# A change to a kernel

A Trainium2 kernel in Tile for eight cores. Each change is traced through the code before it is run; then its result is given, and at the end why.

## The inputs

From the reference program:

~~~python
kernel_name = 'mk_decoder_postln_d1_seqx_r8_69216d'
~~~

The reference program's inputs, by name, type and shape, before any split over the cores:

~~~text
x: bfloat16 [2, 256, 256]
ctx_2048: bfloat16 [2, 512, 256]
L0_attn_W_q: bfloat16 [256, 256]
L0_attn_W_kv: bfloat16 [256, 256]
L0_attn_W_o: bfloat16 [256, 256]
L0_xattn_wq: bfloat16 [256, 2048]
L0_xattn_wk: bfloat16 [256, 512]
L0_xattn_wv: bfloat16 [256, 512]
L0_xattn_wo: bfloat16 [2048, 256]
L0_xattn_wk_ctx: bfloat16 [256, 512]
L0_xattn_wv_ctx: bfloat16 [256, 512]
L0_xattn_q_norm_w: bfloat16 [128]
L0_xattn_k_norm_w: bfloat16 [128]
L0_ffn_w_gate: bfloat16 [1024, 256]
L0_ffn_w_up: bfloat16 [1024, 256]
L0_ffn_w_down: bfloat16 [256, 1024]
~~~

## The kernel

This version passes the check below. Lines that stand in the diff are not repeated here, as marked.

~~~python
import numpy as np
import ml_dtypes
from concourse import mybir
import concourse.bass as bass
BF = mybir.dt.bfloat16
F32 = mybir.dt.float32
U16 = mybir.dt.uint16
I32 = mybir.dt.int32
AF = mybir.ActivationFunctionType
ALU = mybir.AluOpType
AX = mybir.AxisListType
GROUPS = [list(range(8))]
NEG = -1.0e30
SAFE = 60.0
def input_shard_spec():
    g = ("core_a", "core_b")
    r = ("core_a", "core_b", "hbm")
    return {
        "x": ("hbm", None, None),
        "ctx_2048": ("hbm", None, None),
        "L0_xattn_wq": (None, g),
        "L0_xattn_wk": (None, g),
        "L0_xattn_wv": (None, g),
        "L0_xattn_wk_ctx": (None, g),
        "L0_xattn_wv_ctx": (None, g),
        "L0_xattn_wo": (g, None),
        "L0_ffn_w_gate": (r, None),
        "L0_ffn_w_up": (r, None),
        "L0_ffn_w_down": (None, r),
    }
def _tables():
    n = np.arange(16)
    ang = 2 * np.pi * np.outer(np.arange(8), n) / 16
    cos, sin, alt = np.cos(ang), np.sin(ang), (-1.0) ** n
    ua = np.sqrt(2) / 4 * cos
    ua[0] = 0.25
    ub = -np.sqrt(2) / 4 * sin
    ub[0] = alt / 4
    g1 = cos / 16
    g2 = -cos / 16
    g2[0] = alt / 16
    g3 = -sin / 16
    ft = np.zeros((128, 192))
    gd = np.zeros((2, 128, 128))
    bo = np.zeros((128, 128))
    for h in range(8):
        c = slice(16 * h, 16 * h + 16)
        fa = slice(8 * h, 8 * h + 8)
        fb = slice(64 + 8 * h, 72 + 8 * h)
        ft[c, fa] = ua.T
        ft[c, fb] = ub.T
        ft[c, 128 + 8 * h:136 + 8 * h] = ua.T
        gd[0, fa, c], gd[0, fb, c] = g1, g2
        gd[1, fa, c], gd[1, fb, c] = g3, g3
        for u in (fa, fb):
            for w in (fa, fb):
                bo[u, w] = 1
    ident = np.eye(128)
    ones = np.ones((128, 128))
    tri = np.triu(ones)
    c1 = np.concatenate([ident, ft], 1)
    cen = np.eye(256) - 1.0 / 256
    cen = cen.reshape(2, 128, 256).transpose(1, 0, 2).reshape(128, 512)
    c1b = np.concatenate([tri, ones, bo, gd[0].T, gd[1].T], 1)
    inv = 1.0 / 10000.0 ** (np.arange(0, 128, 2) / 128)
    fr = np.outer(inv, np.arange(256))
    cs = np.concatenate([np.cos(fr)] * 2, 0)
    sn = np.concatenate([np.sin(fr), -np.sin(fr)], 0)
# ... lines 69 to 110 stand in the diff
    d1, d1b, dc, d2 = (nc.inline_tensor(t, name=f"tab{i}") for i, t in enumerate(_tables()))
    V, S, G, T = nc.vector, nc.scalar, nc.gpsimd, nc.tensor
    ET = mybir.EngineType
    ORDERED = {ET.PE, ET.Activation, ET.DVE}
    I = ins
    with tc.sbuf_pool(name="sb", bufs=1) as sb, tc.sbuf_pool(name="rot", bufs=3) as rot, \
            tc.psum_pool(name="pa", bufs=4) as pa, tc.psum_pool(name="pc", bufs=2) as pcl, tc.psum_pool(name="psc", bufs=2) as psc:
        def st(shape, dt, name):
            return sb.tile(shape, dt, name=name)
        def A(shape, dt, name):
            return pa.tile(shape, dt, name=name, tag="a")
        def C(shape, dt, name):
            return pcl.tile(shape, dt, name=name, tag="c")
        def Q(shape, dt, name):
            return psc.tile(shape, dt, name=name, tag="s")
        def load(eng, shape, src, name):
            t = st(shape, BF, name)
            eng.dma_start(out=t[:], in_=src)
            return t
        kp = lambda ap: ap.rearrange("(k p) d -> p k d", p=128)
        S.preload_act_table_set("natural_log_exp_and_others")
        x_nat = load(nc.sync, [128, 2, 256], kp(I["x"][0]), "x_nat")
        c1 = load(nc.scalar, [128, 320], d1[:, :], "c1")
        wq0 = load(nc.sync, [128, 2, 256], kp(I["L0_attn_W_q"][:, :]), "wq0")
        wkv0 = load(nc.scalar, [128, 2, 256], kp(I["L0_attn_W_kv"][:, :]), "wkv0")
        c1b = load(nc.sync, [128, 640], d1b[:, :], "c1b")
        ctx = load(nc.gpsimd, [128, 4, 256], kp(I["ctx_2048"][0]), "ctx")
        wo0 = load(nc.sync, [128, 2, 256], kp(I["L0_attn_W_o"][:, :]), "wo0")
        cen = load(nc.sync, [128, 512], dc[:, :], "cen")
        wkvc = st([128, 2, 256], BF, "wkvc")
        nc.sync.dma_start(out=wkvc[:, :, 0:128], in_=kp(I["L0_xattn_wk_ctx"][:, :]))
        nc.sync.dma_start(out=wkvc[:, :, 128:256], in_=kp(I["L0_xattn_wv_ctx"][:, :]))
# ... lines 143 to 149 stand in the diff
        nc.sync.dma_start(out=wkv[:, :, 128:256], in_=kp(I["L0_xattn_wv"][:, :]))
        wffn = st([128, 768], BF, "wffn")
        nc.sync.dma_start(out=wffn[:, 0:256], in_=I["L0_ffn_w_gate"][:, :])
        nc.sync.dma_start(out=wffn[:, 256:512], in_=I["L0_ffn_w_up"][:, :])
        nc.sync.dma_start(out=wffn[:, 512:768].rearrange("p (k c) -> p k c", k=2), in_=kp(I["L0_ffn_w_down"][:, :]))
        wo = load(nc.gpsimd, [128, 4, 256], kp(I["L0_xattn_wo"][:, :]), "wo")
        ident = c1[:, 0:128]
        ft = c1[:, 128:320]
        tri = c1b[:, 0:128]
        ones = c1b[:, 128:256]
        bones = c1b[:, 256:384]
        gm = (c1b[:, 384:512], c1b[:, 512:640])
        cenv = cen[:].rearrange("p (k c) -> p k c", k=2)
        cosT = c2[:, 0:256]
        sinT = c2[:, 256:512]
        maskT = c2[:, 512:640]
# ... lines 166 to 171 stand in the diff
        V.memset(eps6[:], 1e-6)
        va = st([128, 6, 129], BF, "va")
        V.memset(va[:, :, 128:129], 1.0)
        def rsqrt(dst, src, tag, bias=None, scale=1.0, mid=F32):
            l = rot.tile(list(dst.shape), mid, name=f"ln{tag}")
            if bias is None:
                S.activation(out=l[:], in_=src, func=AF.Ln, scale=scale)
            else:
                S.activation(out=l[:], in_=src, func=AF.Ln, bias=bias[0:dst.shape[0], :], scale=scale)
            return S.activation(out=dst, in_=l[:], func=AF.Exp, scale=-0.5)
        tok = lambda t: slice(t * 128, (t + 1) * 128)
        front = tc.manual_schedule(engines=ORDERED)
        front.__enter__()
        xT_p = A([128, 2, 256], BF, "xT_p")
        for k in range(2):
            for t in range(2):
                T.transpose(xT_p[:, k, tok(t)], x_nat[:, t, k * 128:(k + 1) * 128], ident)
        xT = st([128, 2, 256], BF, "xT")
        V.tensor_copy(out=xT[:], in_=xT_p[:])
        wpq = st([128, 2, 256], BF, "wpq")
        wq_p = A([128, 2, 256], F32, "wpq_p")
        for m in range(2):
            for k in range(2):
                T.matmul(wq_p[:, m, k * 128:(k + 1) * 128], lhsT=wq0[:, k, m * 128:(m + 1) * 128], rhs=ft[:, 0:128], start=True, stop=True)
        S.copy(out=wpq[:], in_=wq_p[:])
        wpk = st([128, 2, 384], BF, "wpk")
        for m in range(2):
            w_p = A([128, 384], F32, "wpk_p")
            for k in range(2):
                T.matmul(w_p[:, k * 192:(k + 1) * 192], lhsT=wkv0[:, k, m * 128:(m + 1) * 128], rhs=ft, start=True, stop=True)
            V.tensor_copy(out=wpk[:, m, :], in_=w_p[:])
        kvh = st([128, 2, 2, 192], BF, "kvh")
        ssk = st([128, 2, 2, 8], F32, "ssk")
        rsk1 = st([128, 2, 2, 8], F32, "rsk1")
        rsT = st([128, 2, 256], BF, "rsT")
# ... lines 207 to 233 stand in the diff
                                in1=rsk1[:, t, k].unsqueeze(1).unsqueeze(3).broadcast_to([128, 3, 8, 8]), op=ALU.mult)
            V.tensor_tensor(out=q1T[:, t], in0=q1_p[t][:], in1=rsT[:, t].rearrange("p (o t) -> p o t", o=2), op=ALU.mult)
        def s1_scan(t):
            kc = Q([128, 2, 2, 128], F32, "kc_p")
            for j in range(2):
                for k in range(2):
                    c = slice(j * 64, j * 64 + 128)
                    if t == 0:
                        T.matmul(kc[:, j, k, :], lhsT=kvh[:, 0, k, c], rhs=tri, start=True, stop=True)
# ... lines 243 to 249 stand in the diff
        def s1_res(t):
            p = A([128, 2, 128], F32, "xc_p")
            xc_p[t] = p
            for o in range(2):
                for k in range(2):
                    T.matmul(p[:, o, :], lhsT=cenv[:, k, o * 128:(o + 1) * 128], rhs=xT[:, k, tok(t)], start=(o == 0 and k == 0), stop=False)
        def s1_out(t):
            p = xc_p[t]
            for o in range(2):
# ... lines 259 to 264 stand in the diff
            for o in range(2):
# ... lines 266 to 296 stand in the diff
            wc = C([128, 2], F32, "wc_p")
            for j in range(2):
                T.matmul(wc[:, j:j + 1], lhsT=nw[0:1, j, :], rhs=ident[0:1, 0:1], start=True, stop=True)
            V.tensor_copy(out=wcol[:, 0:2], in_=wc[:])
# ... lines 301 to 324 stand in the diff
            V.tensor_reduce(out=wm[:], in_=nw[:], axis=AX.X, op=ALU.max, apply_absolute_value=True)
            bound = st([1, 1], F32, "bound")
            V.tensor_tensor(out=bound[:], in0=wm[:, 0:1], in1=wm[:, 1:2], op=ALU.mult)
            V.tensor_scalar(out=flag[:], in0=bound[:], scalar1=float(128.0 ** 0.5), scalar2=SAFE, op0=ALU.mult, op1=ALU.is_gt)
# ... lines 329 to 379 stand in the diff
            sT = Q([128, 4, 128], F32, "sT")
            diag = c == 4 + t
# ... lines 382 to 388 stand in the diff
            for h in range(4):
                T.matmul(ob[t][h // 2][:, h % 2, :], lhsT=pT[t][:, c, h, :], rhs=va[:, c, :], start=(c == 0 and h % 2 == 0), stop=(c == 4 + t and h % 2 == 1))
        def finish(t):
            on = rot.tile([128, 4, 128], BF, name="on")
            op = C([128, 4, 128], BF, "oT_p")
            rl = rot.tile([128, 2, 2], F32, name="rl")
            for g in (1, 0):
                V.reciprocal(out=rl[:, g, :], in_=ob[t][g][:, :, 128])
            V.tensor_tensor(out=on[:, 0:2, :], in0=ob[t][0][:, :, 0:128], in1=rl[:, 0, :].unsqueeze(2).broadcast_to([128, 2, 128]), op=ALU.mult)
            for h in (2, 3):
                S.activation(out=on[:, h, :], in_=ob[t][1][:, h - 2, 0:128], func=AF.Copy, scale=rl[:, 1, h - 2:h - 1])
            for h in range(4):
                T.transpose(op[:, h, :], on[:, h, :], ident)
            V.tensor_copy(out=oT[:, :, tok(t)], in_=op[:])
        send = st([128, 8, 2, 32], BF, "send")
        pp = {}
        def wo_res(t):
            pp[t] = C([128, 2, 128], F32, "wo_p")
            for o in range(2):
                T.matmul(pp[t][:, o, :], lhsT=qident, rhs=x1T[:, o, tok(t)], start=o == 0, stop=False)
        def wo_out(t):
            for o in range(2):
# ... lines 411 to 418 stand in the diff
                    V.tensor_copy(out=dst, in_=src)
        wfq = st([128, 768], BF, "wfq")
        wsend = st([128, 768], BF, "wsend")
        wall = st([128, 8, 768], BF, "wall")
        def share_weights():
# ... lines 424 to 430 stand in the diff
            V.tensor_scalar(out=wsend[:, 512:768], in0=wt[:, 512:768], scalar1=wd[:], scalar2=None, op0=ALU.add)
# ... lines 432 to 491 stand in the diff
            cc.remote_dma_broadcast_einops(wall[:], wsend[:], remote_sem=recv, repeat="R p f -> S p R f")
            cc.wait_inc(recv, 16, acquire=[wall[:]])
        _, (unsafe,) = nc.values_load_multi_w_load_instructions(
            flag[:], engines=[ET.PE, ET.Activation, ET.DVE, ET.Pool, ET.SP],
# ... lines 496 to 506 stand in the diff
            for t in range(2):
                nk = 5 + t
                for h in range(4):
                    sc0 = Q([128, 512], F32, "sc0")
                    sc1 = Q([128, 256], F32, "sc1")
                    q = qT[:, t, h, :]
                    T.matmul(sc0[:], lhsT=q, rhs=kn[:, 0:512], start=True, stop=True)
                    n1 = (nk - 4) * 128
                    T.matmul(sc1[:, 0:n1], lhsT=q, rhs=kn[:, 512:nk * 128], start=True, stop=False)
                    T.matmul(sc1[:, n1 - 128:n1], lhsT=ident, rhs=mask, start=False, stop=True)
                    m2 = rot.tile([128, 2], F32, name="m2")
                    V.tensor_reduce(out=m2[:, 0:1], in_=sc0[:], axis=AX.X, op=ALU.max)
                    V.tensor_reduce(out=m2[:, 1:2], in_=sc1[:, 0:n1], axis=AX.X, op=ALU.max)
                    nm = rot.tile([128, 1], F32, name="nm")
                    V.tensor_reduce(out=nm[:], in_=m2[:], axis=AX.X, op=ALU.max, negate=True)
                    pr = rot.tile([128, 768], BF, name="pr")
                    l2 = rot.tile([128, 2], F32, name="l2")
                    S.activation(out=pr[:, 0:512], in_=sc0[:], func=AF.Exp, bias=nm[:], accum_out=l2[:, 0:1])
                    S.activation(out=pr[:, 512:512 + n1], in_=sc1[:, 0:n1], func=AF.Exp, bias=nm[:], accum_out=l2[:, 1:2])
                    ll = rot.tile([128, 1], F32, name="ll")
                    V.tensor_reduce(out=ll[:], in_=l2[:], axis=AX.X, op=ALU.add)
                    rl = rot.tile([128, 1], F32, name="rl2")
                    V.reciprocal(out=rl[:], in_=ll[:])
                    V.tensor_scalar(out=pr[:, 0:nk * 128], in0=pr[:, 0:nk * 128], scalar1=rl[:], scalar2=None, op0=ALU.mult)
                    ptp = C([128, 768], BF, "pT_p")
                    for c in range(nk):
                        T.transpose(ptp[:, c * 128:(c + 1) * 128], pr[:, c * 128:(c + 1) * 128], ident)
                    p2 = rot.tile([128, 768], BF, name="p2")
                    V.tensor_copy(out=p2[:, 0:nk * 128], in_=ptp[:, 0:nk * 128])
                    op = A([128, 128], F32, "o2_p")
                    for c in range(nk):
                        T.matmul(op[:], lhsT=va[:, c, 0:128], rhs=p2[:, c * 128:(c + 1) * 128], start=c == 0, stop=c == nk - 1)
                    S.copy(out=oT[:, h, tok(t)], in_=op[:])
            for t in range(2):
                wo_res(t)
                wo_out(t)
        got = st([128, 2, 8, 32], BF, "got")
        with tc.collective(replica_groups=GROUPS, shared_outs=[got[:]], sems=1) as cc:
            (recv,) = cc.sems
            cc.remote_dma_broadcast_einops(got[:], send[:], remote_sem=recv, rearrange="R p S o j -> S p o R j")
# ... lines 547 to 608 stand in the diff
~~~

## The check

Each version is built for the chip and then run in the instruction-level simulator with its race detector on. The run must end, and the outputs must be finite and agree with the reference within bounds. A version can fail by a data race, a semaphore race, a deadlock, NaN or inf, wrong values, a read of memory that it has not written, or a refusal by the build. The simulator fills memory that was never written with NaN and refuses most reads of bytes that still belong to an earlier tile. Tile gives a tile its slot at its first write; tiles of one tag take their slots in the order in which the code first writes them, while other ready work may be reordered; a deadlock over slots is found when the kernel is built.

## Change 1, to the kernel above

~~~diff
--- before.py
+++ after.py
@@ -69,42 +69,46 @@
     i = np.arange(128)
     maskT = np.where(i[:, None] > i[None, :], NEG, 0.0)
     perm = np.roll(ident, 64, axis=0)
-    c2 = np.concatenate([cs, sn, maskT, maskT.T, 0.25 * ident, perm], 1)
+    blk = np.zeros((128, 128))
+    for q in range(128):
+        blk[(q % 4) * 32 + q // 4, q] = 1
+    c2 = np.concatenate([cs, sn, maskT, maskT.T, 0.25 * ident, perm, blk], 1)
     bf = ml_dtypes.bfloat16
     return c1.astype(bf), c1b.astype(bf), cen.astype(bf), c2.astype(bf)
-def _quant(nc, pool, parts, mfrac, maxn, bcast_eng, tag):
+def _quant(nc, pool, x, o, nr, mfrac, maxn, tag, spread, eng=None, am=None):
     v = nc.vector
+    eng = eng or v
     kk = 1.5 * 2.0 ** 7 * 2.0 ** -mfrac
     lim = maxn / 4
-    st = []
-    for n, (x, o) in enumerate(parts):
-        P, w = x.shape
-        nb = w // 32
-        mk = lambda s, nm: pool.tile(s, BF, name=f"{nm}{tag}{n}")
-        st.append(dict(x=x.rearrange("p (b c) -> p b c", c=32), o=o.rearrange("p (b c) -> p b c", c=32),
-                       am=mk([P, nb], "am"), pw=mk([P, nb], "pw"), iv=mk([P, nb], "iv"),
-                       xn=mk([P, nb, 32], "xn"), ex=mk([P, nb, 32], "ex"), t=mk([P, nb, 32], "tq"),
-                       bc=lambda z, P=P, nb=nb: z[:].unsqueeze(2).broadcast_to([P, nb, 32])))
-    for s in st:
-        v.tensor_reduce(out=s["am"][:], in_=s["x"], axis=AX.X, op=ALU.max, apply_absolute_value=True)
-    for s in st:
-        v.tensor_scalar(out=s["pw"][:].bitcast(U16), in0=s["am"][:].bitcast(U16), scalar1=0x7F80, scalar2=None, op0=ALU.bitwise_and)
-    for s in st:
-        v.tensor_scalar(out=s["iv"][:].bitcast(U16), in0=s["pw"][:].bitcast(U16), scalar1=-1.0, scalar2=float(0x7F00), op0=ALU.mult, op1=ALU.add)
-    for s in st:
-        bcast_eng.tensor_tensor(out=s["xn"][:], in0=s["x"], in1=s["bc"](s["iv"]), op=ALU.mult)
-    for s in st:
-        v.tensor_scalar(out=s["xn"][:], in0=s["xn"][:], scalar1=lim, scalar2=-lim, op0=ALU.min, op1=ALU.max)
-    for s in st:
-        v.tensor_scalar(out=s["ex"][:].bitcast(U16), in0=s["xn"][:].bitcast(U16), scalar1=0x7F80, scalar2=None, op0=ALU.bitwise_and)
-    for s in st:
-        v.tensor_scalar(out=s["ex"][:], in0=s["ex"][:], scalar1=0.25, scalar2=kk, op0=ALU.max, op1=ALU.mult)
-    for s in st:
-        v.tensor_tensor(out=s["t"][:], in0=s["xn"][:], in1=s["ex"][:], op=ALU.add)
-    for s in st:
-        v.tensor_tensor(out=s["t"][:], in0=s["t"][:], in1=s["ex"][:], op=ALU.subtract)
-    for s in st:
-        bcast_eng.tensor_tensor(out=s["o"], in0=s["t"][:], in1=s["bc"](s["pw"]), op=ALU.mult)
+    P, w = x.shape
+    mk = lambda s, nm: pool.tile(s, BF, name=f"{nm}{tag}")
+    cb = lambda z: z.rearrange("p (r c b) -> p r c b", r=nr, b=4)
+    bc = lambda z: z.rearrange("p (r b c) -> p r b c", r=nr, b=4)
+    blocks = lambda z: cb(z).rearrange("p r c b -> p r b c") if spread else bc(z)
+    if am is None:
+        am = mk([P, nr, 4], "am")
+        first = lambda: v.tensor_reduce(out=am[:], in_=blocks(x), axis=AX.X, op=ALU.max, apply_absolute_value=True)
+    else:
+        first = None
+    pw, iv, xn, ex, t = mk([P, nr, 4], "pw"), mk([P, nr, 4], "iv"), mk([P, w], "xn"), mk([P, w], "ex"), mk([P, w], "tq")
+    def scaled(dst, src, z, dst_spread):
+        if spread:
+            return eng.tensor_tensor(out=cb(dst), in0=cb(src), in1=z[:].unsqueeze(2).broadcast_to([P, nr, 32, 4]), op=ALU.mult)
+        d = cb(dst).rearrange("p r c b -> p r b c") if dst_spread else bc(dst)
+        return eng.tensor_tensor(out=d, in0=bc(src), in1=z[:].unsqueeze(3).broadcast_to([P, nr, 4, 32]), op=ALU.mult)
+    u = lambda z: z[:].bitcast(U16)
+    return dict(
+        am=first,
+        pw=lambda: v.tensor_scalar(out=u(pw), in0=u(am), scalar1=0x7F80, scalar2=None, op0=ALU.bitwise_and),
+        iv=lambda: v.tensor_scalar(out=u(iv), in0=u(pw), scalar1=-1.0, scalar2=float(0x7F00), op0=ALU.mult, op1=ALU.add),
+        xn=lambda: scaled(xn[:], x, iv, False),
+        cl=lambda: v.tensor_scalar(out=xn[:], in0=xn[:], scalar1=lim, scalar2=-lim, op0=ALU.min, op1=ALU.max),
+        mk=lambda: v.tensor_scalar(out=u(ex), in0=u(xn), scalar1=0x7F80, scalar2=None, op0=ALU.bitwise_and),
+        mx=lambda: v.tensor_scalar(out=ex[:], in0=ex[:], scalar1=0.25, scalar2=kk, op0=ALU.max, op1=ALU.mult),
+        ad=lambda: v.tensor_tensor(out=t[:], in0=xn[:], in1=ex[:], op=ALU.add),
+        sb=lambda: v.tensor_tensor(out=t[:], in0=t[:], in1=ex[:], op=ALU.subtract),
+        ou=lambda: scaled(o, t[:], pw, True),
+    )
 def kernel(tc, ins, outs):
     nc = tc.nc
     out = outs[0]
@@ -143,7 +147,7 @@
         nw = st([1, 2, 128], BF, "nw")
         nc.sync.dma_start(out=nw[:, 0, :], in_=I["L0_xattn_q_norm_w"][:].partition_broadcast(1))
         nc.sync.dma_start(out=nw[:, 1, :], in_=I["L0_xattn_k_norm_w"][:].partition_broadcast(1))
-        c2 = load(nc.sync, [128, 1024], d2[:, :], "c2")
+        c2 = load(nc.sync, [128, 1152], d2[:, :], "c2")
         wq = load(nc.gpsimd, [128, 2, 512], kp(I["L0_xattn_wq"][:, :]), "wq")
         wkv = st([128, 2, 256], BF, "wkv")
         nc.sync.dma_start(out=wkv[:, :, 0:128], in_=kp(I["L0_xattn_wk"][:, :]))
@@ -166,6 +170,7 @@
         mask = c2[:, 640:768]
         qident = c2[:, 768:896]
         perm = c2[:, 896:1024]
+        blk = c2[:, 1024:1152]
         eps5 = st([128, 1], F32, "eps5")
         V.memset(eps5[:], 1e-5)
         eps6 = st([128, 1], F32, "eps6")
@@ -207,27 +212,33 @@
         q1T = st([128, 2, 2, 128], BF, "q1T")
         prod = st([128, 2, 2, 2, 128], BF, "prod")
         q1_p, kv_p, ssT_p = [], [], []
-        def s1_proj(t):
+        def s1_q(t):
             p = A([128, 2, 128], F32, "q1_p")
             q1_p.append(p)
             for o in range(2):
                 for k in range(2):
                     T.matmul(p[:, o, :], lhsT=wpq[:, k, o * 128:(o + 1) * 128], rhs=xT[:, k, tok(t)], start=k == 0, stop=k == 1)
+        def s1_kv(t):
             p = A([128, 2, 192], F32, "kv1_p")
             kv_p.append(p)
             for k in range(2):
                 T.matmul(p[:], lhsT=xT[:, k, tok(t)], rhs=wpk[:, k, :], start=k == 0, stop=k == 1)
+        def s1_sq(t):
             sqT = rot.tile([128, 256], BF, name="sqT")
             S.activation(out=sqT[:], in_=q1_p[t][:].rearrange("p o t -> p (o t)"), func=AF.Square)
             sq = rot.tile([128, 2, 128], F32, name="sq")
-            S.activation(out=sq[:], in_=p[:, :, 0:128], func=AF.Square)
+            S.activation(out=sq[:], in_=kv_p[t][:, :, 0:128], func=AF.Square)
+            s1_sqs[t] = sq
             ss = Q([128, 256], F32, "ssT_p")
             ssT_p.append(ss)
             T.matmul(ss[:], lhsT=bones, rhs=sqT[:], start=True, stop=True)
-            V.tensor_reduce(out=ssk[:, t], in_=sq[:].rearrange("p k (a h c) -> p k h a c", a=2, h=8), axis=AX.XY, op=ALU.add)
-        def s1_norm(t):
+        s1_sqs = {}
+        def s1_red(t):
+            V.tensor_reduce(out=ssk[:, t], in_=s1_sqs[t][:].rearrange("p k (a h c) -> p k h a c", a=2, h=8), axis=AX.XY, op=ALU.add)
+        def s1_rs(t):
             rsqrt(rsk1[:, t], ssk[:, t], "s1")
             rsqrt(rsT[:, t], ssT_p[t][:], "qT")
+        def s1_norm(t):
             for k in range(2):
                 V.tensor_tensor(out=kvh[:, t, k].rearrange("p (a h c) -> p a h c", a=3, h=8),
                                 in0=kv_p[t][:, k].rearrange("p (a h c) -> p a h c", a=3, h=8),
@@ -243,7 +254,10 @@
                     else:
                         T.matmul(kc[:, j, k, :], lhsT=kvh[:, 0, k, c], rhs=ones, start=True, stop=False)
                         T.matmul(kc[:, j, k, :], lhsT=kvh[:, 1, k, c], rhs=tri, start=False, stop=True)
-            V.tensor_tensor(out=prod[:, t], in0=kc[:], in1=q1T[:, t].unsqueeze(1).broadcast_to([128, 2, 2, 128]), op=ALU.mult)
+            kcs[t] = kc
+        kcs = {}
+        def s1_prod(t):
+            V.tensor_tensor(out=prod[:, t], in0=kcs[t][:], in1=q1T[:, t].unsqueeze(1).broadcast_to([128, 2, 2, 128]), op=ALU.mult)
         x1T = st([128, 2, 256], BF, "x1T")
         mm = st([128, 2, 2, 256], BF, "mm")
         xc_p = {}
@@ -259,6 +273,8 @@
                 for j in range(2):
                     for k in range(2):
                         T.matmul(p[:, o, :], lhsT=mm[:, j, k, o * 128:(o + 1) * 128], rhs=prod[:, t, j, k, :], start=False, stop=(o == 1 and j == 1 and k == 1))
+        def s1_var(t):
+            p = xc_p[t]
             sq = rot.tile([128, 2, 128], BF, name="sqx")
             S.activation(out=sq[:], in_=p[:], func=AF.Square)
             v = Q([128, 128], F32, "var_p")
@@ -266,31 +282,36 @@
                 T.matmul(v[:], lhsT=ones, rhs=sq[:, o, :], start=o == 0, stop=o == 1)
             rstd = rot.tile([128, 128], F32, name="rstd1")
             rsqrt(rstd[:], v[:], "x1", bias=eps5, scale=1.0 / 256)
+            rstd1[t] = rstd
+        rstd1 = {}
+        def s1_apply(t):
+            p, rstd = xc_p[t], rstd1[t]
             V.tensor_tensor(out=x1T[:, :, tok(t)], in0=p[:], in1=rstd[:].unsqueeze(1).broadcast_to([128, 2, 128]), op=ALU.mult)
-        def mix():
+        woT = st([128, 2, 256], BF, "woT")
+        def mix1():
             woT_p = C([128, 2, 256], F32, "woT_p")
             for k in range(2):
                 for o in range(2):
                     T.matmul(woT_p[:, k, :], lhsT=wo0[:, o, k * 128:(k + 1) * 128], rhs=cenv[:, o, :], start=o == 0, stop=o == 1)
-            woT = st([128, 2, 256], BF, "woT")
-            S.copy(out=woT[:], in_=woT_p[:])
+            V.tensor_copy(out=woT[:], in_=woT_p[:])
+        def mix2():
             for j in range(2):
                 m_p = C([128, 2, 256], F32, "mm_p")
                 for k in range(2):
                     T.matmul(m_p[:, k, :], lhsT=gm[j], rhs=woT[:, k, :], start=True, stop=True)
-                if j:
-                    V.tensor_copy(out=mm[:, j], in_=m_p[:])
-                else:
-                    S.copy(out=mm[:, j], in_=m_p[:])
+                S.copy(out=mm[:, j], in_=m_p[:])
         kT = st([128, 768], BF, "kT")
-        rsk = st([128, 6], F32, "rsk")
+        rsk = st([128, 2], F32, "rsk")
         cT = st([128, 2, 512], BF, "cT")
         def ctx_T():
             for k in range(2):
                 cp = C([128, 512], BF, "cT_p")
                 for t in range(4):
                     T.transpose(cp[:, tok(t)], ctx[:, t, k * 128:(k + 1) * 128], ident)
-                V.tensor_copy(out=cT[:, k, :], in_=cp[:])
+                cps[k] = cp
+        cps = {}
+        def ctx_Tc(k):
+            V.tensor_copy(out=cT[:, k, :], in_=cps[k][:])
         wcol = st([128, 3], F32, "wcol")
         tabs = st([128, 4, 256], BF, "tabs")
         def norm_tables():
@@ -301,24 +322,32 @@
             V.tensor_scalar(out=wcol[:, 2:3], in0=wc[:, 0:1], scalar1=float(128.0 ** -0.5), scalar2=None, op0=ALU.mult)
         def rope_tables():
             for j, w in enumerate((2, 1)):
-                V.tensor_scalar(out=tabs[:, 2 * j], in0=cosT, scalar1=wcol[:, w:w + 1], scalar2=None, op0=ALU.mult)
-                V.tensor_scalar(out=tabs[:, 2 * j + 1], in0=sinT, scalar1=wcol[:, w:w + 1], scalar2=None, op0=ALU.mult)
-        def ctx_kv():
+                G.tensor_scalar(out=tabs[:, 2 * j], in0=cosT, scalar1=wcol[:, w:w + 1], scalar2=1.0, op0=ALU.mult, op1=ALU.mult)
+                G.tensor_scalar(out=tabs[:, 2 * j + 1], in0=sinT, scalar1=wcol[:, w:w + 1], scalar2=1.0, op0=ALU.mult, op1=ALU.mult)
+        cx = {}
+        def ctx_k():
             p = C([128, 512], F32, "ck_p")
             for k in range(2):
                 T.matmul(p[:], lhsT=wkvc[:, k, 0:128], rhs=cT[:, k, :], start=k == 0, stop=k == 1)
             sq = st([128, 512], BF, "sqc")
             S.activation(out=sq[:], in_=p[:], func=AF.Square)
-            S.activation(out=kT[:, 0:512], in_=p[:], func=AF.Copy, scale=wcol[:, 1:2])
+            ps = Q([128, 512], F32, "cs_p")
+            T.matmul(ps[:], lhsT=ones, rhs=sq[:], start=True, stop=True)
+            cx.update(p=p, ps=ps)
+        def ctx_ln():
+            cx["ln"] = st([128, 512], F32, "lnc")
+            S.activation(out=cx["ln"][:], in_=cx["ps"][:], func=AF.Ln, bias=eps6[:], scale=1.0 / 128)
+        def ctx_exp():
+            cx["rs"] = st([128, 512], BF, "rsc")
+            S.activation(out=cx["rs"][:], in_=cx["ln"][:], func=AF.Exp, scale=-0.5)
+        def ctx_kT():
+            V.scalar_tensor_tensor(out=kT[:, 0:512], in0=cx["p"][:], scalar=wcol[:, 1:2], in1=cx["rs"][:], op0=ALU.mult, op1=ALU.mult)
+        def ctx_v():
             pv = C([128, 4, 128], F32, "cv_p")
             for t in range(4):
                 for k in range(2):
                     T.matmul(pv[:, t, :], lhsT=cT[:, k, tok(t)], rhs=wkvc[:, k, 128:256], start=k == 0, stop=k == 1)
             V.tensor_copy(out=va[:, 0:4, 0:128], in_=pv[:])
-            ps = C([128, 4], F32, "cs_p")
-            for t in range(4):
-                T.matmul(ps[:, t:t + 1], lhsT=sq[:, tok(t)], rhs=ones[:, 0:1], start=True, stop=True)
-            rsqrt(rsk[:, 0:4], ps[:], "c", bias=eps6, scale=1.0 / 128)
         flag = st([1, 1], I32, "flag")
         def bound_flag():
             wm = st([1, 2], F32, "wm")
@@ -329,51 +358,59 @@
         qT = st([128, 2, 4, 128], BF, "qT")
         oT = st([128, 4, 256], BF, "oT")
         qp, kvp, sqs, rsq, tabq = {}, {}, {}, {}, {}
-        def proj(t):
+        bc4 = lambda z: z.unsqueeze(1).broadcast_to([128, 4, 128])
+        def proj_q(t):
             p = A([128, 4, 128], F32, "q_p")
             qp[t] = p
             for h in range(4):
                 for k in range(2):
                     T.matmul(p[:, h, :], lhsT=wq[:, k, h * 128:(h + 1) * 128], rhs=x1T[:, k, tok(t)], start=k == 0, stop=k == 1)
+        def proj_kv(t):
             r = A([128, 4, 128], F32, "kv_p")
             kvp[t] = r
             for k in range(2):
                 T.matmul(r[:, 0, :], lhsT=wkv[:, k, 0:128], rhs=x1T[:, k, tok(t)], start=k == 0, stop=k == 1)
             for k in range(2):
                 T.matmul(r[:, 1, :], lhsT=x1T[:, k, tok(t)], rhs=wkv[:, k, 128:256], start=k == 0, stop=k == 1)
+        def proj_sq(t):
             sq = rot.tile([128, 4, 128], BF, name="sqq")
-            S.activation(out=sq[:], in_=p[:], func=AF.Square)
+            S.activation(out=sq[:], in_=qp[t][:], func=AF.Square)
             sk = rot.tile([128, 128], BF, name="sqk")
-            S.activation(out=sk[:], in_=r[:, 0, :], func=AF.Square)
+            S.activation(out=sk[:], in_=kvp[t][:, 0, :], func=AF.Square)
             sqs[t] = (sq, sk)
+        def proj_ssq(t):
+            ss = (Q if t == 0 else C)([128, 4, 128], F32, "ssq_p")
+            T.matmul(ss[:], lhsT=ones, rhs=sqs[t][0][:], start=True, stop=True)
+            rsq[t] = ss
+        def proj_rs(t):
+            rs = rot.tile([128, 512], BF, name="rsq")
+            rsqrt(rs[:], rsq[t][:].rearrange("p h t -> p (h t)"), "q", bias=eps6, scale=1.0 / 128)
+            rsq[t] = rs
+        def proj_rope(t):
             ta = rot.tile([128, 4, 128], BF, name="ta")
             tb = rot.tile([128, 4, 128], BF, name="tb")
-            bc = lambda z: z.unsqueeze(1).broadcast_to([128, 4, 128])
-            V.tensor_tensor(out=ta[:], in0=p[:], in1=bc(tabs[:, 0, tok(t)]), op=ALU.mult)
-            V.tensor_tensor(out=tb[:], in0=p[:], in1=bc(tabs[:, 1, tok(t)]), op=ALU.mult)
+            V.tensor_tensor(out=ta[:], in0=qp[t][:], in1=bc4(tabs[:, 0, tok(t)]), op=ALU.mult)
+            V.tensor_tensor(out=tb[:], in0=qp[t][:], in1=bc4(tabs[:, 1, tok(t)]), op=ALU.mult)
+            acc = C([128, 4, 128], F32, "acc_p")
+            T.matmul(acc[:], lhsT=ident, rhs=ta[:], start=True, stop=False)
+            T.matmul(acc[:], lhsT=perm, rhs=tb[:], start=False, stop=True)
+            tabq[t] = acc
+        def proj_k(t):
+            r = kvp[t]
             ka = rot.tile([128, 128], BF, name="ka")
             kb = rot.tile([128, 128], BF, name="kb")
             V.tensor_tensor(out=ka[:], in0=r[:, 0, :], in1=tabs[:, 2, tok(t)], op=ALU.mult)
             V.tensor_tensor(out=kb[:], in0=r[:, 0, :], in1=tabs[:, 3, tok(t)], op=ALU.mult)
-            tabq[t] = (ta, tb, ka, kb)
-        def proj2(t):
-            sq, sk = sqs[t]
-            ta, tb, ka, kb = tabq[t]
-            r = kvp[t]
-            ss = C([128, 4, 128], F32, "ssq_p")
-            T.matmul(ss[:], lhsT=ones, rhs=sq[:], start=True, stop=True)
-            rs = rot.tile([128, 512], BF, name="rsq")
-            rsqrt(rs[:], ss[:].rearrange("p h t -> p (h t)"), "q", bias=eps6, scale=1.0 / 128)
-            acc = C([128, 4, 128], F32, "acc_p")
-            T.matmul(acc[:], lhsT=ident, rhs=ta[:], start=True, stop=False)
-            T.matmul(acc[:], lhsT=perm, rhs=tb[:], start=False, stop=True)
             T.matmul(r[:, 2, :], lhsT=ident, rhs=ka[:], start=True, stop=False)
             T.matmul(r[:, 2, :], lhsT=perm, rhs=kb[:], start=False, stop=True)
-            T.matmul(r[:, 3, 0:1], lhsT=sk[:], rhs=ones[:, 0:1], start=True, stop=True)
-            S.copy(out=va[:, 4 + t, 0:128], in_=r[:, 1, :])
-            V.tensor_tensor(out=qT[:, t], in0=acc[:], in1=rs[:].rearrange("p (h t) -> p h t", h=4), op=ALU.mult)
-            V.tensor_copy(out=kT[:, 512 + t * 128:640 + t * 128], in_=r[:, 2, :])
-            rsqrt(rsk[:, 4 + t:5 + t], r[:, 3, 0:1], "k", bias=eps6, scale=1.0 / 128)
+            T.matmul(r[:, 3, 0:1], lhsT=sqs[t][1][:], rhs=ones[:, 0:1], start=True, stop=True)
+        def proj_qT(t):
+            V.tensor_tensor(out=qT[:, t], in0=tabq[t][:], in1=rsq[t][:].rearrange("p (h t) -> p h t", h=4), op=ALU.mult)
+        def proj_kT(t):
+            V.tensor_copy(out=kT[:, 512 + t * 128:640 + t * 128], in_=kvp[t][:, 2, :])
+        def proj_v(t):
+            S.copy(out=va[:, 4 + t, 0:128], in_=kvp[t][:, 1, :])
+            rsqrt(rsk[:, t:t + 1], kvp[t][:, 3, 0:1], "k", bias=eps6, scale=1.0 / 128)
         pT = [st([128, 5 + t, 4, 128], BF, f"pT{t}") for t in range(2)]
         ob = {}
         def score(t, c):
@@ -382,7 +419,7 @@
             T.matmul(sT[:], lhsT=kT[:, c * 128:(c + 1) * 128], rhs=qT[:, t], start=True, stop=not diag)
             if diag:
                 T.matmul(sT[:], lhsT=ident, rhs=maskT.unsqueeze(1).broadcast_to([128, 4, 128]), start=False, stop=True)
-            S.activation(out=pT[t][:, c], in_=sT[:], func=AF.Exp, scale=rsk[:, c:c + 1])
+            S.activation(out=pT[t][:, c], in_=sT[:], func=AF.Exp, scale=rsk[:, c - 4:c - 3] if c >= 4 else 1.0)
         def av(t, c):
             if c == 0:
                 ob[t] = [A([128, 2, 129], F32, "o_p") for _ in range(2)]
@@ -411,8 +448,8 @@
                 for h in range(4):
                     T.matmul(pp[t][:, o, :], lhsT=wo[:, h, o * 128:(o + 1) * 128], rhs=oT[:, h, tok(t)], start=False, stop=(o == 1 and h == 3))
             for o in range(2):
-                dst = send[:, 4 * t:4 * t + 4, o, :]
-                src = pp[t][:, o, :].rearrange("p (s j) -> p s j", s=4)
+                dst = send[:, :, o, 16 * t:16 * t + 16]
+                src = pp[t][:, o, :].rearrange("p (j s) -> p s j", s=8)
                 if o:
                     S.copy(out=dst, in_=src)
                 else:
@@ -424,7 +461,7 @@
             wt = C([128, 768], BF, "wt_p")
             for j in range(6):
                 T.transpose(wt[:, j * 128:(j + 1) * 128], wfq[:, j * 128:(j + 1) * 128], ident)
-            V.tensor_copy(out=wsend[:, 0:512], in_=wt[:, 0:512])
+            V.tensor_copy(out=wsend[:, 0:512].rearrange("p (k c b) -> p k b c", k=4, b=4), in_=wt[:, 0:512].rearrange("p (k b c) -> p k b c", k=4, b=4))
             wd = st([128, 1], F32, "wd")
             V.tensor_reduce(out=wd[:], in_=wt[:, 512:768], axis=AX.X, op=ALU.add)
             V.tensor_scalar(out=wd[:], in0=wd[:], scalar1=-1.0 / 256, scalar2=None, op0=ALU.mult)
@@ -432,60 +469,107 @@
         def centre_wo():
             ws = st([128, 4], F32, "ws")
             V.tensor_reduce(out=ws[:], in_=wo[:], axis=AX.X, op=ALU.add)
-            V.tensor_scalar(out=ws[:], in0=ws[:], scalar1=-1.0 / 256, scalar2=None, op0=ALU.mult)
-            for h in range(4):
-                V.tensor_scalar(out=wo[:, h, :], in0=wo[:, h, :], scalar1=ws[:, h:h + 1], scalar2=None, op0=ALU.add)
-        s1_proj(0)
-        s1_proj(1)
+            wm4 = st([128, 4], BF, "wm4")
+            V.tensor_scalar(out=wm4[:], in0=ws[:], scalar1=1.0 / 256, scalar2=None, op0=ALU.mult)
+            G.tensor_tensor(out=wo[:], in0=wo[:], in1=wm4[:].unsqueeze(2).broadcast_to([128, 4, 256]), op=ALU.subtract)
+        wqs = _quant(nc, sb, wffn[:], wfq[:], 6, 1, 6.0, "w", False, eng=G)
+        s1_q(0)
+        s1_kv(0)
+        s1_sq(0)
+        mix1()
+        s1_red(0)
+        s1_q(1)
+        s1_kv(1)
+        s1_rs(0)
+        s1_sq(1)
+        mix2()
         s1_norm(0)
-        mix()
         s1_scan(0)
+        s1_red(1)
+        ctx_T()
+        s1_prod(0)
+        s1_res(0)
+        s1_rs(1)
+        ctx_Tc(0)
+        ctx_Tc(1)
+        norm_tables()
+        rope_tables()
+        s1_out(0)
+        s1_var(0)
         s1_norm(1)
-        s1_res(0)
-        s1_out(0)
         s1_scan(1)
-        ctx_T()
-        norm_tables()
-        bound_flag()
-        rope_tables()
+        ctx_k()
+        s1_prod(1)
         s1_res(1)
+        s1_apply(0)
+        wqs["am"]()
+        wqs["pw"]()
+        wqs["iv"]()
+        wqs["xn"]()
+        proj_q(0)
+        proj_kv(0)
+        ctx_ln()
         s1_out(1)
-        ctx_kv()
-        proj(0)
-        proj2(0)
-        _quant(nc, sb, [(wffn[:], wfq[:])], 1, 6.0, G, "w")
-        share_weights()
-        proj(1)
+        proj_sq(0)
+        proj_ssq(0)
+        ctx_exp()
+        proj_rs(0)
+        proj_rope(0)
+        proj_k(0)
+        ctx_kT()
+        s1_var(1)
+        proj_qT(0)
+        proj_kT(0)
+        ctx_v()
+        proj_v(0)
+        s1_apply(1)
         score(0, 0)
         score(0, 1)
-        proj2(1)
+        proj_q(1)
+        proj_kv(1)
+        proj_sq(1)
+        proj_ssq(1)
         av(0, 0)
         score(0, 2)
+        proj_rope(1)
+        proj_k(1)
+        proj_rs(1)
         av(0, 1)
         score(0, 3)
+        proj_qT(1)
+        proj_kT(1)
+        wqs["cl"]()
+        wqs["mk"]()
+        wqs["mx"]()
+        wqs["ad"]()
+        wqs["sb"]()
+        wqs["ou"]()
         av(0, 2)
         score(0, 4)
+        proj_v(1)
         av(0, 3)
         score(1, 0)
-        centre_wo()
         av(0, 4)
         score(1, 1)
         finish(0)
+        centre_wo()
         av(1, 0)
         score(1, 2)
+        share_weights()
         av(1, 1)
         score(1, 3)
-        wo_res(0)
-        wo_out(0)
         av(1, 2)
         score(1, 4)
         av(1, 3)
         score(1, 5)
+        wo_res(0)
+        wo_out(0)
         av(1, 4)
         av(1, 5)
         wo_res(1)
         finish(1)
         wo_out(1)
+        bound_flag()
         front.__exit__(None, None, None)
         with tc.collective(replica_groups=GROUPS, shared_outs=[wall[:]], sems=1) as cc:
             (recv,) = cc.sems
@@ -496,11 +580,12 @@
             min_val=0, max_val=1, skip_runtime_bounds_check_because="the flag is the result of a comparison")
         with tc.If(unsafe != 0):
             kn = st([128, 768], BF, "kn")
-            for c in range(6):
+            V.tensor_copy(out=kn[:, 0:512], in_=kT[:, 0:512])
+            for c in (4, 5):
                 tp = C([128, 128], BF, "kn_p")
                 T.transpose(tp[:], kT[:, c * 128:(c + 1) * 128], ident)
                 kr = rot.tile([128, 128], BF, name="kr")
-                V.tensor_scalar(out=kr[:], in0=tp[:], scalar1=rsk[:, c:c + 1], scalar2=None, op0=ALU.mult)
+                V.tensor_scalar(out=kr[:], in0=tp[:], scalar1=rsk[:, c - 4:c - 3], scalar2=None, op0=ALU.mult)
                 tp = C([128, 128], BF, "kn_p")
                 T.transpose(tp[:], kr[:], ident)
                 V.tensor_copy(out=kn[:, c * 128:(c + 1) * 128], in_=tp[:])
@@ -547,62 +632,82 @@
             cc.wait_inc(recv, 16, acquire=[got[:]])
         back = tc.manual_schedule(engines=ORDERED)
         back.__enter__()
-        def zero_mean_norm(src, dst, tag):
+        def inv_std(src, tag):
             junk = rot.tile([64, 256], BF, name=f"junk{tag}")
             ss = rot.tile([64, 1], F32, name=f"ss{tag}")
             S.activation(out=junk[:], in_=src, func=AF.Square, accum_out=ss[:])
             rstd = rot.tile([64, 1], F32, name=f"rstd{tag}")
-            last = rsqrt(rstd[:], ss[:], f"l{tag}", bias=eps5, scale=1.0 / 256)
-            V.tensor_scalar(out=dst, in0=src, scalar1=rstd[:], scalar2=None, op0=ALU.mult)
-            return last
+            rsqrt(rstd[:], ss[:], f"l{tag}", bias=eps5, scale=1.0 / 256)
+            return rstd
         px = A([64, 256], F32, "x2_p")
         for o in range(2):
             for r in range(4):
-                T.matmul(px[:, o * 128:(o + 1) * 128], lhsT=got[:, o, 2 * r:2 * r + 2, :].rearrange("p r j -> p (r j)"), rhs=ident, start=r == 0, stop=r == 3)
+                T.matmul(px[:, o * 128:(o + 1) * 128], lhsT=got[:, o, 2 * r:2 * r + 2, :].rearrange("p r j -> p (r j)"), rhs=blk, start=r == 0, stop=r == 3)
+        amr = st([64, 2, 4], F32, "amr")
+        V.tensor_reduce(out=amr[:], in_=px[:].rearrange("p (r c b) -> p r b c", r=2, b=4), axis=AX.X, op=ALU.max, apply_absolute_value=True)
+        rstd = inv_std(px[:], "2")
+        S.preload_act_table_set("silu_and_others")
         x2 = st([64, 256], BF, "x2")
-        zero_mean_norm(px[:], x2[:], "2")
-        S.preload_act_table_set("silu_and_others")
         xq = st([64, 256], BF, "xq")
-        _quant(nc, sb, [(x2[:, k * 128:(k + 1) * 128], xq[:, k * 128:(k + 1) * 128]) for k in range(2)], 3, 7.5, V, "x")
+        amx = st([64, 2, 4], BF, "amx")
+        half = lambda z, k: z[:, k * 128:(k + 1) * 128]
+        qx = [_quant(nc, sb, half(x2, k), half(xq, k), 1, 3, 7.5, f"x{k}", True, am=amx[:, k:k + 1, :]) for k in range(2)]
+        V.tensor_scalar(out=amx[:], in0=amr[:], scalar1=rstd[:], scalar2=None, op0=ALU.mult)
+        V.tensor_scalar(out=half(x2, 0), in0=half(px, 0), scalar1=rstd[:], scalar2=None, op0=ALU.mult)
+        for k in range(2):
+            qx[k]["pw"]()
+        V.tensor_scalar(out=half(x2, 1), in0=half(px, 1), scalar1=rstd[:], scalar2=None, op0=ALU.mult)
+        for z in ("iv", "xn", "cl", "mk", "mx", "ad", "sb", "ou"):
+            for k in range(2):
+                qx[k][z]()
         xqT = st([128, 2, 64], BF, "xqT")
         xqp = C([128, 2, 64], BF, "xqT_p")
+        py = C([64, 256], F32, "y_p")
         for k in range(2):
-            T.transpose(xqp[:, k, :], xq[:, k * 128:(k + 1) * 128], ident[0:64, 0:64])
-            V.tensor_copy(out=xqT[:, k, :], in_=xqp[:, k, :])
-        py = C([64, 256], F32, "y_p")
-        T.matmul(py[:], lhsT=ident[0:64, 0:64], rhs=x2[:], start=True, stop=False)
+            T.transpose(xqp[:, k, :], half(xq, k), ident[0:64, 0:64])
+        V.tensor_copy(out=xqT[:, 0, :], in_=xqp[:, 0, :])
+        S.copy(out=xqT[:, 1, :], in_=xqp[:, 1, :])
+        T.matmul(py[:], lhsT=ident[0:64, 0:64], rhs=x2[:].rearrange("p (r c b) -> p r b c", r=2, b=4), start=True, stop=False)
         hh = st([128, 2, 256], BF, "hh")
         hq = st([128, 2, 256], BF, "hq")
         sg = st([128, 2, 256], BF, "sg")
+        pu = {}
         for c in range(2):
             pg = A([128, 256], F32, "g_p")
-            pu = A([128, 256], F32, "u_p")
-            for j, p in enumerate((pg, pu)):
+            pu[c] = A([128, 256], F32, "u_p")
+            for j, p in enumerate((pg, pu[c])):
                 for hf in range(2):
                     r0 = hf * 4 + 2 * c
                     for k in range(2):
                         T.matmul(p[hf * 64:(hf + 1) * 64, :].rearrange("p (r i) -> p r i", r=2), lhsT=xqT[:, k, :],
                                  rhs=wall[:, r0:r0 + 2, j * 256 + k * 128:j * 256 + (k + 1) * 128], start=k == 0, stop=k == 1)
             S.activation(out=sg[:, c], in_=pg[:], func=AF.Silu)
-            V.tensor_tensor(out=hh[:, c], in0=pu[:], in1=sg[:, c], op=ALU.mult)
         S.preload_act_table_set("natural_log_exp_and_others")
-        _quant(nc, sb, [(hh[:, c], hq[:, c]) for c in range(2)], 3, 7.5, V, "h")
+        qh = [_quant(nc, sb, hh[:, c], hq[:, c], 2, 3, 7.5, f"h{c}", True) for c in range(2)]
+        for c in range(2):
+            qh[c]["hh"] = lambda c=c: V.tensor_tensor(out=hh[:, c], in0=pu[c][:], in1=sg[:, c], op=ALU.mult)
+        for w in "0hh 0am 1hh 0pw 1am 0iv 1pw 0xn 1iv 0cl 1xn 0mk 1cl 0mx 1mk 0ad 1mx 0sb 1ad 0ou 1sb 1ou".split():
+            qh[int(w[0])][w[1:]]()
         hT = st([128, 2, 2, 128], BF, "hT")
+        hp = [A([128, 2, 128], BF, "hT_p") for _ in range(2)]
         for c in range(2):
-            hp = A([128, 2, 128], BF, "hT_p")
             for j in range(2):
-                T.transpose(hp[:, j, :], hq[:, c, j * 128:(j + 1) * 128], ident)
-            V.tensor_copy(out=hT[:, c], in_=hp[:])
+                T.transpose(hp[c][:, j, :], hq[:, c, j * 128:(j + 1) * 128], ident)
+            S.copy(out=hT[:, c, 0], in_=hp[c][:, 0])
+            if c:
+                V.tensor_copy(out=hT[:, c, 1], in_=hp[c][:, 1])
+            else:
+                S.copy(out=hT[:, c, 1], in_=hp[c][:, 1])
             for j in range(2):
                 for hf in range(2):
                     T.matmul(py[:], lhsT=hT[:, c, j, hf * 64:(hf + 1) * 64], rhs=wall[:, hf * 4 + 2 * c + j, 512:768], start=False, stop=(c == 1 and j == 1 and hf == 1))
+        rstd = inv_std(py[:], "3")
         x3 = st([64, 256], BF, "x3")
-        zero_mean_norm(py[:], x3[:], "3")
+        V.tensor_scalar(out=x3[:], in0=py[:], scalar1=rstd[:], scalar2=None, op0=ALU.mult)
         back.__exit__(None, None, None)
         every = st([64, 8, 256], BF, "every")
         with tc.collective(replica_groups=GROUPS, shared_outs=[every[:]], sems=1) as cc:
             (recv,) = cc.sems
             cc.remote_dma_broadcast_einops(every[:], x3[:], remote_sem=recv, repeat="R p f -> S p R f")
             cc.wait_inc(recv, 16, acquire=[every[:]])
-        for b, eng in enumerate((nc.sync, nc.scalar)):
-            eng.dma_start(out=out[b].rearrange("(r j) f -> j r f", r=8), in_=every[b * 32:(b + 1) * 32])
+        nc.sync.dma_start(out=out[:, :, :].flatten().rearrange("(p r f) -> p r f", r=8, f=256), in_=every[:])
~~~

### Trace

1. The hunks, in the diff's order.
- `_tables`: adds `blk`; `c2` grows to 1152 columns.
- `_quant`: now a dict of stage lambdas with a `spread` layout; tiles `am/pw/iv/xn/ex/tq` in `sb`.
- Stage 1: `s1_proj`, `s1_norm`, `s1_scan` and `s1_out` are split; tags "a" and "s".
- `mix1/mix2`, `ctx_T/ctx_Tc`: tag "c". `rope_tables` moves to `G`.
- `ctx_k..ctx_v`: context keys are normalised inside `kT`; `rsk` shrinks to 2 columns; `cs_p` moves to tag "s".
- `proj*`: split; `ssq_p` takes tag "s" for t=0 and "c" for t=1.
- `send`: new token split. `wsend`: permuted copy. `centre_wo`: subtraction on `G`.
- The issue order is rewritten; the fallback branch uses `rsk[:, c - 4:c - 3]`.
- Back part: `blk`, `amr`, `amx`, `half`, interleaved quantisation, two `hp` tiles, one output DMA.

2. `c2`: 256+256+128+128+128+128+128 = 1152, matching the load and `c2[:, 1024:1152]`. `blk[(q % 4) * 32 + q // 4, q] = 1` makes output column q=4c+b hold feature 32b+c: q=0 gives 0, q=1 gives 32, q=127 gives 127. This is a permutation within 128.

3. `_quant` for weights: nr=6, w=768=6·4·32. `blocks(x)` is `bc(x)`, the same 24 groups of 32 as before. `xn` stays natural; `ou` writes `wfq` as (r c b). The input `am` is local and written by `wqs["am"]` before `pw` reads it. `G` touches only SBUF here, so the GpSimd ban on PSUM does not arise.

4. Do the permutations cancel? Transposing `wfq` block j puts spread features on partitions. For gate and up the partitions are spread model features, and `wsend[:, 0:512]` is written through "(k c b) -> p k b c", so hidden columns become spread. For down, partitions are spread hidden units and the 256 columns remain natural. `px` through `blk` is spread, so `xqT` partitions match `wall`. `hh` is spread in hidden units and meets down's spread partitions. The residual uses `x2` viewed as (r b c), natural, matching down's columns. All contractions agree.

5. Does the residual matmul fail on shape, py [64,256] against rhs [64,2,4,32]? The old and new `T.matmul(p[:], ... rhs=wpk[:, k, :])` pairs [128,2,192] with [128,384]; equal element counts are accepted there. Here 2·4·32=256 agrees. The operand starts at partition 0 and steps within the partition.

6. Tokens: `src` splits (j s) with s=8, shape [128,8,16], as `send[:, :, o, 16t:16t+16]` has. Rank s gets token 128t+8j+s at slot 16t+j. Slot m therefore holds token 8m+s. Row p=32b+m of `every` with rank r must go to flat row b·256+8m+r = 8p+r, which is exactly "(p r f)" with r=8, f=256. First: p=0, r=0 gives row 0. Last: p=63, r=7 gives 511. Correct.

7. Tag "a", four slots. Order, after `xT_p`, `wpq_p` and the two `wpk_p`, which are copied out before it: q1_0, kv_0, q1_1, kv_1, xc0, xc1, q0, kv0, q1', kv1', o, o, o, o. xc0 and xc1 take slots freed by `s1_norm(0)`, issued before `s1_res(0)`. q0 and kv0 take those freed by `s1_norm(1)`. q1' takes xc0's after `s1_apply(0)`; kv1' follows `s1_apply(1)`. The first o pair follows `proj_rope(0)` and `proj_v(0)`; the second follows `proj_rope(1)` and `proj_v(1)`. No release lies behind its waiter.

8. Tag "s", two slots: ssT0, ssT1, kc0, var0, kc1, cs, ssq0, var1, scores. kc0 needs `s1_rs(0)`, earlier; var0 needs `s1_rs(1)` or `s1_prod(0)`, both earlier; kc1 has the other. cs needs var0's Ln, inside `s1_var(0)`. ssq0 needs `s1_prod(1)`; var1 needs `ctx_ln`, earlier. score(0,0) needs `proj_rs(0)`, score(0,1) var1's Ln. Later scores follow the Exp two scores back. Closed.

9. Tag "c", two slots: woT, mm0, mm1, cT0, cT1, wc, ck, acc0, cv, ssq1, acc1, op0, wt, wo0, wo1, op1. cT0 and cT1 are both held until `ctx_Tc`, and wc comes after both. ck stays until `ctx_kT`, but between them only acc0 is needed, in wc's slot. cv gets ck's, ssq1 gets acc0's after `proj_qT(0)`, acc1 gets cv's. op0 follows `proj_rs(1)`, wt follows `proj_qT(1)`. wo1 gets wt's slot before `finish(1)` asks for wo0's, freed in `wo_out(0)`. No cycle.

10. Back part: px, then pg0, pu0, pg1, pu1. Only pu1 needs px's slot, whose last reader is the second `half(px, 1)` scaling, before PE's gate work. `hp` take slots freed by Silu. "c" holds xqT_p and y_p, first written in that order.

11. PSUM bits in `kv_p`: `r[:, 2, :]` begins with start=True and clears the bank's bits while slots 0 and 1 hold data. The Trainium skill's PSUM page says bits, not data, are cleared; those groups were finished. `r[:, 3, 0:1]` starts after slot 2's pair. ACT squaring q_p beside DVE reading it shares a bank, but Tile serialises a same-bank pair.

12. Context scaling: `ones`ᵀ·sq gives every partition the column sum, so `rsc` scales each key column, and `score` uses 1.0 for c<4. For c=4 and 5 it reads columns 0 and 1, written by `proj_v(0)` before score(0,4) and `proj_v(1)` before score(1,5). The fallback copies `kT[:, 0:512]` unscaled, consistently. `scalar_tensor_tensor` has one PSUM tensor input, the limit the Trainium skill's PSUM page gives for VectorE.

13. Activation maxima: `amx` is the rounded max|px|·rstd; rounding is monotone and rstd positive, so it equals the maximum of rounded `x2`. `am=amx[:, k:k+1, :]` is [64,1,4], as `pw`. It is written before either `pw` stage. The string "0hh 0am 1hh ..." keeps hh, am, pw, iv, xn, cl, mk, mx, ad, sb, ou ordered for each index.

14. `centre_wo`: the mean is rounded to bf16 and subtracted on `G` before `wo_out(0)` reads `wo`. The error is a small fraction of a small mean. `rope_tables` on `G` has SBUF operands and precedes `proj_rope(0)`. `bound_flag` still precedes the flag load.

15. Weighed together, every slot release precedes its claimant and the layouts cancel. The riskiest new access is the spread layout running through `wfq`, `wsend` and `px`; the x2 view "p (r c b) -> p r b c" closes it. The remainder of doubt is in builder acceptance of `.flatten()` and the new patterns. The forecast is a pass.

Verdict before the run: it passes the check (chance of passing: 85 in 100).

### Result

The version passed the check.

## Why change 1 passed

A near version deadlocked:

~~~text
concourse.bass_interp.DeadlockException: Deadlock detected!
Tile wc_p_285 (needed by I-286, InstMatmult from kernel.py::320) is waiting for a slot of tag 'c' of pool 'pc' (bufs=2); all of that tag's slots are held by cT_p_263, cT_p_268.
If the tiles on a line above must be live at the same time, raise bufs= for their tag or give some of them another tag.
Core 0, ins I-287, InstMatmult from kernel.py::320 deadlocked waiting for instruction I-286, InstMatmult from kernel.py::320 to start in instruction I-287
Core 0, ins I-288, InstTensorCopy from kernel.py::321 deadlocked waiting for instruction I-287, InstMatmult from kernel.py::320 to complete in instruction I-288
[cut]
~~~

From that version to this one:

~~~diff
--- before.py
+++ after.py
@@ -491,8 +491,8 @@
         s1_res(0)
         s1_rs(1)
+        ctx_Tc(0)
+        ctx_Tc(1)
         norm_tables()
         rope_tables()
-        ctx_Tc(0)
-        ctx_Tc(1)
         s1_out(0)
         s1_var(0)
~~~

The easiest place to break was tag "c" of the pool `pc`, which has two slots. The new `ctx_T` writes two `cT_p` tiles, one per k, and keeps both in `cps`, so both slots are held until `ctx_Tc` copies them out with `V.tensor_copy(out=cT[:, k, :], in_=cps[k][:])`. The next "c" tile in code order is `wc_p`, written inside `norm_tables`.

In this version `ctx_Tc(0)` and `ctx_Tc(1)` stand before `norm_tables()`. When the `wc_p` matmul asks for a slot, the reader that frees the first `cT_p` has already been issued.

The near version differs only in placing those two calls after `rope_tables()`. Its message says that `wc_p_285` waits for a slot of tag 'c' held by `cT_p_263` and `cT_p_268`. The copies that would free them come later on the Vector engine than the `wcol` copy, which itself waits for the `wc_p` matmuls; the message shows that wait for I-288. `front` is a manual schedule over `ORDERED`, which lists PE, Activation and DVE, so the Vector order appears to be kept as written.

The rule comes from the message: tiles of one tag that are live together need that many slots. In the old code `ctx_T` copied each tile inside its own loop.

The trace in hindsight. The forecast was right. Step 9 decided it: "cT0 and cT1 are both held until `ctx_Tc`, and wc comes after both" is the exact order that the near version reverses.

Step 8 holds: of the slots left by ssT1 and kc0, var0 takes one and kc1 the other, and the calls that free them, `s1_rs(1)` and `s1_prod(0)`, both precede var0 and kc1. No count in steps 2 to 6 or 9 changes on recounting.

Step 5 inferred operand acceptance from an older matmul, and step 15 left `.flatten()` and the new patterns open; the result settles both, for the build and simulator. What the chip does was not run.

To carry over. When a change splits a loop that filled and drained tiles of one tag into a filling function and a draining one, count the tiles held between them against `bufs`, and, where they hold all the slots and a manual schedule keeps the order as written, check that the draining calls come before the next first write of that tag.
